# A change to a kernel

A Trainium2 kernel in Tile for eight cores. Each change is traced through the code before it is run; then its result is given, and at the end why.

## The inputs

From the reference program:

~~~python
kernel_name = 'mk_conv_preact_d1_conv_nchw64_bc1bca'
_drawn_inputs = setup_float32
def setup_float32(seed: int = 0):
    np.random.seed(seed)
    _w = jnp.asarray
    def _rec_inputs():
        import jax
        import jax.numpy as jnp
        _gk = jax.random.key(0)
        x = -7.109e-05 + 0.9999 * jax.random.normal(jax.random.fold_in(_gk, 1), (16, 64, 256, 256), jnp.float32)
        return x
    x = _rec_inputs()
    def _L0_conv_setup():
        import jax, jax.numpy as jnp
        import numpy as np
        EPS = 1e-08
        QMAX = 127.0
        def _act_quant(x):
            xc = jnp.clip(x, -8.0, 8.0)
            s = jnp.maximum(jnp.max(jnp.abs(jax.lax.stop_gradient(xc))), EPS) / QMAX
            x_int = jnp.clip(jnp.round(xc / s), -QMAX, QMAX)
            return xc + jax.lax.stop_gradient(x_int * s - xc)
        def _weight_quant(w):
            s = jnp.maximum(jnp.mean(jnp.abs(w), axis=(1, 2, 3), keepdims=True), EPS)
            w_q = jnp.clip(jnp.round(w / s), -1.0, 1.0)
            return w + jax.lax.stop_gradient(w_q * s - w)
        key = jax.random.key(0)
        k1, k2 = jax.random.split(key)
        x = jax.random.normal(k1, (16, 64, 256, 256), dtype=jnp.float32)
        w = jax.random.normal(k2, (64, 64, 1, 1), dtype=jnp.float32) * np.sqrt(2.0 / 64.0)
        return {'x': x, 'weight': w}
    _L0_conv_all = _L0_conv_setup()
    _L0_conv_in = {k: v for k, v in _L0_conv_all.items() if k in ('weight', )}
    del _L0_conv_all
    return {
        "x": x,
        "L0_conv_weight": _L0_conv_in["weight"],
    }
def setup_float32(seed=0):
    import zlib
    import numpy as np
    out = dict(_drawn_inputs(seed))
    spreads = {}
    factors = {}
    for name, (base, spread) in spreads.items():
        noise = np.random.default_rng([zlib.crc32(name.encode()), seed]).standard_normal(out[name].shape)
        drawn = base * np.exp(spread * noise) if base else spread * noise
        out[name] = jnp.asarray(drawn.astype(out[name].dtype))
    for name, factor in factors.items():
        out[name] = (out[name] * factor).astype(out[name].dtype)
    return out
def setup_inputs():
    return {k: jnp.asarray(v).astype(jnp.bfloat16) for k, v in setup_float32(0).items()}
~~~

## The kernel

This version passes the check below.

~~~python
from contextlib import ExitStack
import numpy as np
from concourse import mybir
from concourse.libnrt import (
    PhysicalAddress,
    get_dma_mask_from_physical,
    logical_to_physical_core_id,
)
BF = mybir.dt.bfloat16
F16 = mybir.dt.float16
F32 = mybir.dt.float32
ALU = mybir.AluOpType
ACTF = mybir.ActivationFunctionType
AX = mybir.AxisListType
CORES = 8
IMGS = 2
CS = 16
NS = 64 // CS
PC = 128 // CS
SC = 512 * CS
ST = IMGS * NS
LB = 2048
NL = SC // LB
NSUM = 256
UNIT = 512
GROUP_N = 2 * 65536
EPS_GN = 1e-5
OFFSET = 1536.0
BLOCKS = [512, 512, 1024] + [2048] * 3
MAXB = 2048
NA = [1] * 8
AENG = [["pool"] * 4] * 8
def input_shard_spec():
    return {"x": (("core_a", "core_b", "hbm"), None, None, None)}
def _peer(arm, rank):
    base = arm.logical - arm.logical % CORES
    phys = logical_to_physical_core_id(base + rank, arm.node_id_4, trn_type="TRN2")
    return PhysicalAddress.from_phys(phys, arm.node_id_4)
def _mask(src, dst):
    return get_dma_mask_from_physical(src.phys, dst.phys)
def kernel(tc, ins, outs):
    nc = tc.nc
    x, w, out = ins["x"], ins["L0_conv_weight"], outs[0]
    pid = nc.partition_id()
    groups = [list(range(CORES))]
    xin = x[:, :, :, :].rearrange("b c h w -> (b c h w)").rearrange(
        "(s p f) -> s p f", s=ST, p=128
    )
    oview = out[:, :, :, :].rearrange("b c h w -> (b c h w)").rearrange(
        "(r s p f) -> r s p f", r=CORES, s=ST, p=128
    )
    part = np.arange(128)
    gmat = (part[:, None] // (2 * PC) == part[None, :] // (2 * PC)).astype(np.float32) / GROUP_N
    ident = np.eye(128, dtype=np.float32)
    dmask = (part[:, None] % PC == np.arange(PC)[None, :]).astype(np.float32)
    cmat = nc.inline_tensor(np.concatenate([gmat, ident, dmask], axis=1).astype(np.float32), name="cmat")
    with (
        tc.sbuf_pool(name="big", bufs=1) as big,
        tc.sbuf_pool(name="cst", bufs=1) as cst,
        tc.psum_pool(name="pss", bufs=1) as pss,
        ExitStack() as stack,
        ExitStack() as p1stack,
    ):
        xt = big.tile([128, ST, SC], BF, name="xt")
        p1 = p1stack.enter_context(tc.sbuf_pool(name="p1", bufs=1))
        for s in range(ST):
            for k in range(NL):
                nc.sync.dma_start(
                    out=xt[:, s, k * LB : (k + 1) * LB], in_=xin[s, :, k * LB : (k + 1) * LB]
                )
        c32 = cst.tile([128, 256 + PC], F32, name="c32")
        nc.scalar.dma_start(out=c32[:], in_=cmat[:, :])
        wsb = cst.tile([64, 64], BF, name="wsb")
        nc.scalar.dma_start(out=wsb[:], in_=w[:, :, :, :].rearrange("o c a b -> o (c a b)"))
        g32, i32, d32 = c32[:, 0:128], c32[:, 128:256], c32[:, 256 : 256 + PC]
        gb = cst.tile([128, 128], BF, name="gb")
        nc.vector.tensor_scalar(gb[:], g32, -1.0, None, ALU.mult)
        gp = cst.tile([128, 128], BF, name="gp")
        nc.vector.tensor_copy(gp[:], g32)
        ib = cst.tile([128, 128], BF, name="ib")
        nc.vector.tensor_copy(ib[:], i32)
        ones1 = cst.tile([1, 128], F32, name="ones1")
        nc.vector.memset(ones1[:], 1.0)
        offv = cst.tile([128, 1], BF, name="offv")
        nc.vector.memset(offv[:], -OFFSET)
        wf = p1.tile([64, 64], F32, name="wf")
        nc.vector.tensor_copy(wf[:], wsb[:])
        sw = cst.tile([64, 1], F32, name="sw")
        nc.vector.tensor_reduce(sw[:], wf[:], AX.X, ALU.add, apply_absolute_value=True)
        nc.vector.tensor_scalar(sw[:], sw[:], 1.0 / 64.0, 1e-8, ALU.mult, ALU.max)
        rw = cst.tile([64, 1], F32, name="rw")
        nc.vector.reciprocal(rw[:], sw[:])
        wq = p1.tile([64, 64], F32, name="wq")
        magic = 12582912.0
        nc.vector.tensor_scalar(wq[:], wf[:], rw[:], 1.0, ALU.mult, ALU.min)
        nc.vector.tensor_scalar(wq[:], wq[:], -1.0, magic, ALU.max, ALU.add)
        nc.vector.tensor_scalar(wq[:], wq[:], -magic, sw[:], ALU.add, ALU.mult)
        wx = p1.tile([64, 64, PC], F32, name="wx")
        for k in range(PC):
            nc.vector.tensor_copy(wx[:, :, k], wq[:])
        wl = p1.tile([128, NS, 64, PC], F32, name="wl")
        for i in range(NS):
            pt = pss.tile([128, 64], F32, name="misc")
            nc.tensor.matmul(
                pt[:],
                wx[:].rearrange("o c k -> o (c k)")[:, i * 128 : (i + 1) * 128],
                i32[0:64, 0:64],
                start=True,
                stop=True,
            )
            for k in range(PC):
                nc.vector.tensor_scalar(
                    wl[:, i, :, k], pt[:], d32[:, k : k + 1], None, ALU.mult
                )
        nm = cst.tile([128, ST], F32, name="nm")
        sa = cst.tile([128, ST], F32, name="sa")
        sb = cst.tile([128, ST], F32, name="sb")
        eq = cst.tile([128, ST], F32, name="eq")
        sq = cst.tile([128, ST, 8], F32, name="sq")
        ext = cst.tile([128, ST, 2, NL], F32, name="ext")
        bm = cst.tile([128, ST, NL], F32, name="bm")
        nc.gpsimd.memset(ext[:], -3.0e38)
        nc.gpsimd.memset(bm[:], 0.0)
        jnk = p1.tile([128, LB], BF, name="jnk")
        dscr = p1.tile([128, LB], BF, name="dscr")
        rot = [p1.tile([128, LB], BF, name=f"rot{i}") for i in range(4)]
        nrot = 0
        nsum = LB // NSUM
        def sums(dst, src, mat, n, st, sp):
            for j in range(n // NSUM):
                nc.tensor.matmul(
                    dst,
                    mat[:],
                    src[:, j * NSUM : (j + 1) * NSUM],
                    start=st and j == 0,
                    stop=sp and j == n // NSUM - 1,
                )
        def streamed(s, k, eng):
            xc = xt[:, s, k * LB : (k + 1) * LB]
            sums(P[s][0], xc, gb, LB, k == 0, k == NA[s] - 1)
            for g, sign in enumerate((1.0, -1.0)):
                nc.vector.tensor_scalar(
                    dscr[:], xc, sign, -3.0e38, ALU.mult, ALU.max, accum_out=ext[:, s, g, k : k + 1]
                )
            if eng == "act":
                nc.scalar.activation(jnk[:], xc, ACTF.Square, accum_out=sq[:, s, C[s] : C[s] + 1])
                C[s] += 1
            else:
                nonlocal nrot
                d = rot[nrot % 4][:]
                nrot += 1
                nc.gpsimd.tensor_tensor(d, xc, xc, ALU.mult)
                sums(P[s][2], d, gp, LB, F[s], False)
                F[s] = False
        def centred(s, k, eng):
            nonlocal nrot
            xc = xt[:, s, k * LB : (k + 1) * LB]
            d = rot[nrot % 4][:]
            nrot += 1
            nc.scalar.activation(
                d, xc, ACTF.Square, bias=nm[:, s : s + 1], accum_out=sq[:, s, C[s] : C[s] + 1]
            )
            C[s] += 1
            nc.vector.tensor_scalar(
                d, d, 1.0, 0.0, ALU.mult, ALU.max, accum_out=bm[:, s, k : k + 1]
            )
        def means(s):
            nc.scalar.activation(jnk[:, 0:NSUM], P[s][0], ACTF.Identity, accum_out=sa[:, s : s + 1])
            nc.scalar.activation(jnk[:, 0:NSUM], P[s][1], ACTF.Identity, accum_out=sb[:, s : s + 1])
            nc.scalar.activation(
                nm[:, s : s + 1], sb[:, s : s + 1], ACTF.Identity, bias=sa[:, s : s + 1]
            )
        def close(s):
            nc.tensor.matmul(P[s][2][:, 0 : C[s]], g32, sq[:, s, 0 : C[s]], start=F[s], stop=True)
            nc.scalar.activation(jnk[:, 0:NSUM], P[s][2], ACTF.Identity, accum_out=eq[:, s : s + 1])
        P, C, F = {}, {}, {}
        def rest(s):
            means(s)
            todo = [(k, 0) for k in range(NA[s], NL)]
            return todo
        pend = []
        with tc.psum_pool(name="pst", bufs=2) as pst:
            for s in range(ST):
                t1 = pst.tile([128, 2 * NSUM], F32, name="t1")
                t2 = pst.tile([128, NSUM], F32, name="t2")
                P[s] = (t1[:, 0:NSUM], t1[:, NSUM : 2 * NSUM], t2[:])
                C[s], F[s] = 0, True
                if s:
                    pend = rest(s - 1)
                for k in range(NL):
                    if k < NA[s]:
                        streamed(s, k, AENG[s][k])
                    else:
                        sums(
                            P[s][1], xt[:, s, k * LB : (k + 1) * LB], gb, LB, k == NA[s], k == NL - 1
                        )
                    if pend:
                        kk, e = pend.pop(0)
                        centred(s - 1, kk, e)
                for kk, e in pend:
                    centred(s - 1, kk, e)
                pend = []
                if s:
                    close(s - 1)
            for kk, e in rest(ST - 1):
                centred(ST - 1, kk, e)
            close(ST - 1)
            e2 = cst.tile([128, ST, 2], F32, name="e2")
            nc.vector.tensor_reduce(e2[:], ext[:], AX.X, ALU.max)
            pm = cst.tile([128, ST], F32, name="pm")
            nc.vector.tensor_tensor(pm[:], e2[:, :, 0], nm[:], ALU.add)
            m2 = cst.tile([128, ST], F32, name="m2")
            nc.vector.tensor_tensor(m2[:], e2[:, :, 1], nm[:], ALU.subtract)
            nc.vector.tensor_tensor(m2[:], m2[:], pm[:], ALU.max)
            nc.vector.tensor_tensor(m2[:], m2[:], m2[:], ALU.mult)
            b2 = cst.tile([128, ST], F32, name="b2")
            nc.vector.tensor_reduce(b2[:], bm[:], AX.X, ALU.max)
            nc.vector.tensor_tensor(m2[:], m2[:], b2[:], ALU.max)
            var = cst.tile([128, ST], F32, name="var")
            for s in range(ST):
                nc.vector.tensor_scalar(
                    var[:, s : s + 1], nm[:, s : s + 1], NA[s] / NL, None, ALU.mult
                )
            nc.vector.scalar_tensor_tensor(var[:], sa[:], -2.0, var[:], ALU.mult, ALU.add)
            nc.vector.tensor_tensor(var[:], var[:], nm[:], ALU.mult)
            nc.vector.tensor_tensor(var[:], var[:], eq[:], ALU.add)
            nc.vector.tensor_scalar(var[:], var[:], 0.0, EPS_GN, ALU.max, ALU.add)
            rv = cst.tile([128, ST], F32, name="rv")
            nc.vector.reciprocal(rv[:], var[:])
            nc.vector.tensor_tensor(m2[:], m2[:], rv[:], ALU.mult)
            lmax = cst.tile([128, 1], F32, name="lmax")
            nc.vector.tensor_reduce(lmax[:], m2[:], AX.X, ALU.max)
        ptr = pss.tile([1, 128], F32, name="misc")
        nc.tensor.transpose(ptr[:], lmax[:], i32)
        mine = cst.tile([1, 1], F32, name="mine")
        nc.vector.tensor_reduce(mine[:], ptr[:], AX.X, ALU.max)
        every = cst.tile([1, CORES, 1], F32, name="every")
        with tc.collective(replica_groups=groups, shared_outs=[every[:]], sems=1) as cc:
            inc = cc.remote_dma_broadcast_einops(
                every[:], mine[:], remote_sem=cc.sems[0], repeat="R p c -> S p R c"
            )
            cc.wait_inc(cc.sems[0], inc, acquire=[every[:]])
        ra = cst.tile([128, ST], F32, name="ra")
        nc.scalar.activation(ra[:], rv[:], ACTF.Sqrt, scale=127.0 * 127.0)
        rb = cst.tile([128, ST], F32, name="rb")
        nc.vector.tensor_tensor(rb[:], ra[:], nm[:], ALU.mult)
        pg = pss.tile([128, CORES], F32, name="misc")
        nc.tensor.matmul(pg[:], ones1[:], every[:].rearrange("p r c -> p (r c)"), start=True, stop=True)
        g2 = cst.tile([128, 1], F32, name="g2")
        nc.vector.tensor_reduce(g2[:], pg[:], AX.X, ALU.max)
        nc.vector.tensor_scalar(g2[:], g2[:], 64.0, 1e-16, ALU.min, ALU.max)
        gmax = cst.tile([128, 1], F32, name="gmax")
        nc.scalar.activation(gmax[:], g2[:], ACTF.Sqrt)
        inv = cst.tile([128, 1], F32, name="inv")
        nc.vector.reciprocal(inv[:], gmax[:])
        av = cst.tile([128, ST], F32, name="av")
        nc.vector.tensor_scalar(av[:], ra[:], inv[:], None, ALU.mult)
        bv = cst.tile([128, ST], F32, name="bv")
        nc.vector.tensor_scalar(bv[:], rb[:], inv[:], OFFSET, ALU.mult, ALU.add)
        wb = cst.tile([128, NS, 64 * PC], BF, name="wb")
        nc.vector.tensor_scalar(
            wb[:].rearrange("p i f -> p (i f)"),
            wl[:].rearrange("p i o k -> p (i o k)"),
            gmax[:],
            1.0 / 127.0,
            ALU.mult,
            ALU.mult,
        )
        pb = pss.tile([128, NS], F32, name="misc")
        for j in range(NS):
            for i in range(NS):
                nc.tensor.matmul(
                    pb[:, j : j + 1],
                    wb[:, i, j * 128 : (j + 1) * 128],
                    offv[:],
                    start=(i == 0),
                    stop=(i == NS - 1),
                )
        bias = cst.tile([128, NS], F32, name="bias")
        nc.vector.tensor_copy(bias[:], pb[:])
        p1stack.close()
        slp = stack.enter_context(tc.sbuf_pool(name="slp", bufs=1))
        qp = stack.enter_context(tc.sbuf_pool(name="qp", bufs=2))
        slots = [slp.tile([128, 7, MAXB], BF, name=f"slot{k}") for k in range(2)]
        psu = stack.enter_context(tc.psum_pool(name="psu", bufs=2))
        rnd = 0
        for img in range(IMGS):
            c0 = 0
            for bs in BLOCKS:
                qs = []
                for u in range(0, bs, 2 * UNIT):
                    ulen = min(2 * UNIT, bs - u)
                    q = qp.tile([128, NS, 2 * UNIT], F16, name="q")
                    for i in range(NS):
                        s = img * NS + i
                        nc.vector.tensor_scalar(
                            q[:, i, 0:ulen],
                            xt[:, s, c0 + u : c0 + u + ulen],
                            av[:, s : s + 1],
                            bv[:, s : s + 1],
                            ALU.mult,
                            ALU.add,
                        )
                    nc.vector.tensor_scalar(
                        q[:, :, 0:ulen],
                        q[:, :, 0:ulen],
                        OFFSET - 127.0,
                        OFFSET + 127.0,
                        ALU.max,
                        ALU.min,
                    )
                    qs.append(q)
                for j in range(NS):
                    s = img * NS + j
                    for u in range(0, bs, 2 * UNIT):
                        ulen = min(2 * UNIT, bs - u)
                        ps = psu.tile([128, 2 * UNIT], F32, name="ps")
                        for v in range(0, ulen, UNIT):
                            o = ps[:, v : v + UNIT]
                            for i in range(NS):
                                nc.tensor.matmul(
                                    o,
                                    wb[:, i, j * 128 : (j + 1) * 128],
                                    qs[u // (2 * UNIT)][:, i, v : v + UNIT],
                                    start=(i == 0),
                                    stop=False,
                                )
                            nc.tensor.matmul(
                                o, ib[:], xt[:, s, c0 + u + v : c0 + u + v + UNIT], start=False, stop=True
                            )
                        nc.scalar.activation(
                            xt[:, s, c0 + u : c0 + u + ulen],
                            ps[:, 0:ulen],
                            ACTF.Identity,
                            bias=bias[:, j : j + 1],
                        )
                    sl = slots[rnd % 2]
                    with tc.collective(
                        replica_groups=groups, shared_outs=[sl[:]], sems=1, stream=rnd % 2, alternate_barrier_sems=True
                    ) as cc:
                        for arm in tc.SwitchCoreId([mybir.EngineType.Pool], n=256):
                            r = arm.logical % CORES
                            dst = _peer(arm, 0)
                            if r:
                                cc.remote_dma(
                                    sl[:, r - 1, 0:bs],
                                    xt[:, s, c0 : c0 + bs],
                                    remote_sem=cc.sems[0],
                                    pid=dst.pnc,
                                    routing_id=dst.rid,
                                    dma_engine_mask=_mask(arm.pa, dst),
                                )
                            else:
                                cc.wait_entry_barrier(synchronizes=[sl[:]])
                                total = sum(
                                    _mask(_peer(arm, k), dst).bit_count() for k in range(1, CORES)
                                )
                                cc.wait_inc(cc.sems[0], total, acquire=[sl[:]])
                    with tc.If(pid == 0):
                        nc.sync.dma_start(
                            out=oview[0, s, :, c0 : c0 + bs], in_=xt[:, s, c0 : c0 + bs]
                        )
                        for r in range(1, CORES):
                            nc.sync.dma_start(
                                out=oview[r, s, :, c0 : c0 + bs], in_=sl[:, r - 1, 0:bs]
                            )
                    rnd += 1
                c0 += bs
~~~

## The check

Each version is built for the chip and then run in the instruction-level simulator with its race detector on. The run must end, and the outputs must be finite and agree with the reference within bounds. A version can fail by a data race, a semaphore race, a deadlock, NaN or inf, wrong values, a read of memory that it has not written, or a refusal by the build. The simulator fills memory that was never written with NaN and refuses most reads of bytes that still belong to an earlier tile. Tile gives a tile its slot at its first write; tiles of one tag take their slots in the order in which the code first writes them, while other ready work may be reordered; a deadlock over slots is found when the kernel is built.

## Change 1, to the kernel above

~~~diff
--- before.py
+++ after.py
@@ -19,17 +19,37 @@
 PC = 128 // CS
 SC = 512 * CS
 ST = IMGS * NS
-LB = 2048
-NL = SC // LB
-NSUM = 256
+MAXSPAN = 3072
+NSUM = 128
 UNIT = 512
 GROUP_N = 2 * 65536
 EPS_GN = 1e-5
 OFFSET = 1536.0
-BLOCKS = [512, 512, 1024] + [2048] * 3
-MAXB = 2048
-NA = [1] * 8
-AENG = [["pool"] * 4] * 8
+BLOCKS = [[256, 256, 512] + [1024] * 7, [1024] * 8]
+SLOTS = 4
+SLOTC = 1024
+LEAD = 2
+LOADS = [[2048] * 4] * 7 + [[2048] * 3 + [1024, 512, 512]]
+STREAMED = [
+    [(2048, "pool"), (2048, "act")],
+    [(2048, "pool"), (1024, "pool")],
+    [(2560, "pool")],
+    [(2560, "pool")],
+    [(2560, "pool")],
+    [(2560, "pool")],
+    [(2560, "pool")],
+    [(2048, "pool"), (2048, "act")],
+]
+CENTRED = [
+    [2048, 2048],
+    [2560, 2560],
+    [2816, 2816],
+    [2816, 2816],
+    [2816, 2816],
+    [2816, 2816],
+    [2816, 2816],
+    [1536, 1536, 1024],
+]
 def input_shard_spec():
     return {"x": (("core_a", "core_b", "hbm"), None, None, None)}
 def _peer(arm, rank):
@@ -64,10 +84,10 @@
         xt = big.tile([128, ST, SC], BF, name="xt")
         p1 = p1stack.enter_context(tc.sbuf_pool(name="p1", bufs=1))
         for s in range(ST):
-            for k in range(NL):
-                nc.sync.dma_start(
-                    out=xt[:, s, k * LB : (k + 1) * LB], in_=xin[s, :, k * LB : (k + 1) * LB]
-                )
+            c0 = 0
+            for n in LOADS[s]:
+                nc.sync.dma_start(out=xt[:, s, c0 : c0 + n], in_=xin[s, :, c0 : c0 + n])
+                c0 += n
         c32 = cst.tile([128, 256 + PC], F32, name="c32")
         nc.scalar.dma_start(out=c32[:], in_=cmat[:, :])
         wsb = cst.tile([64, 64], BF, name="wsb")
@@ -95,6 +115,7 @@
         nc.vector.tensor_scalar(wq[:], wf[:], rw[:], 1.0, ALU.mult, ALU.min)
         nc.vector.tensor_scalar(wq[:], wq[:], -1.0, magic, ALU.max, ALU.add)
         nc.vector.tensor_scalar(wq[:], wq[:], -magic, sw[:], ALU.add, ALU.mult)
+        nc.vector.tensor_scalar(wq[:], wq[:], 1.0 / 127.0, None, ALU.mult)
         wx = p1.tile([64, 64, PC], F32, name="wx")
         for k in range(PC):
             nc.vector.tensor_copy(wx[:, :, k], wq[:])
@@ -112,99 +133,101 @@
                 nc.vector.tensor_scalar(
                     wl[:, i, :, k], pt[:], d32[:, k : k + 1], None, ALU.mult
                 )
+        sab = cst.tile([128, ST, 2], F32, name="sab")
         nm = cst.tile([128, ST], F32, name="nm")
-        sa = cst.tile([128, ST], F32, name="sa")
-        sb = cst.tile([128, ST], F32, name="sb")
         eq = cst.tile([128, ST], F32, name="eq")
         sq = cst.tile([128, ST, 8], F32, name="sq")
-        ext = cst.tile([128, ST, 2, NL], F32, name="ext")
-        bm = cst.tile([128, ST, NL], F32, name="bm")
+        ext = cst.tile([128, ST, 2, 4], F32, name="ext")
+        bm = cst.tile([128, ST, 4], F32, name="bm")
         nc.gpsimd.memset(ext[:], -3.0e38)
         nc.gpsimd.memset(bm[:], 0.0)
-        jnk = p1.tile([128, LB], BF, name="jnk")
-        dscr = p1.tile([128, LB], BF, name="dscr")
-        rot = [p1.tile([128, LB], BF, name=f"rot{i}") for i in range(4)]
+        jnk = p1.tile([128, MAXSPAN], BF, name="jnk")
+        dscr = p1.tile([128, MAXSPAN], BF, name="dscr")
+        rot = [p1.tile([128, MAXSPAN], BF, name=f"rot{i}") for i in range(4)]
         nrot = 0
-        nsum = LB // NSUM
+        def scratch(n):
+            nonlocal nrot
+            nrot += 1
+            return rot[nrot % 4][:, 0:n]
         def sums(dst, src, mat, n, st, sp):
-            for j in range(n // NSUM):
+            for j in range(0, n, NSUM):
                 nc.tensor.matmul(
                     dst,
                     mat[:],
-                    src[:, j * NSUM : (j + 1) * NSUM],
+                    src[:, j : j + NSUM],
                     start=st and j == 0,
-                    stop=sp and j == n // NSUM - 1,
-                )
-        def streamed(s, k, eng):
-            xc = xt[:, s, k * LB : (k + 1) * LB]
-            sums(P[s][0], xc, gb, LB, k == 0, k == NA[s] - 1)
+                    stop=sp and j + NSUM == n,
+                )
+        def streamed(s, k, c, n, eng):
+            xc = xt[:, s, c : c + n]
             for g, sign in enumerate((1.0, -1.0)):
                 nc.vector.tensor_scalar(
-                    dscr[:], xc, sign, -3.0e38, ALU.mult, ALU.max, accum_out=ext[:, s, g, k : k + 1]
+                    dscr[:, 0:n], xc, sign, -3.0e38, ALU.mult, ALU.max, accum_out=ext[:, s, g, k : k + 1]
                 )
             if eng == "act":
-                nc.scalar.activation(jnk[:], xc, ACTF.Square, accum_out=sq[:, s, C[s] : C[s] + 1])
+                nc.scalar.activation(jnk[:, 0:n], xc, ACTF.Square, accum_out=sq[:, s, C[s] : C[s] + 1])
                 C[s] += 1
             else:
-                nonlocal nrot
-                d = rot[nrot % 4][:]
-                nrot += 1
+                d = scratch(n)
                 nc.gpsimd.tensor_tensor(d, xc, xc, ALU.mult)
-                sums(P[s][2], d, gp, LB, F[s], False)
-                F[s] = False
-        def centred(s, k, eng):
-            nonlocal nrot
-            xc = xt[:, s, k * LB : (k + 1) * LB]
-            d = rot[nrot % 4][:]
-            nrot += 1
+                late.append((s, d, n))
+        def centred(s, k, c, n):
+            xc = xt[:, s, c : c + n]
+            d = scratch(n)
             nc.scalar.activation(
                 d, xc, ACTF.Square, bias=nm[:, s : s + 1], accum_out=sq[:, s, C[s] : C[s] + 1]
             )
             C[s] += 1
-            nc.vector.tensor_scalar(
-                d, d, 1.0, 0.0, ALU.mult, ALU.max, accum_out=bm[:, s, k : k + 1]
-            )
-        def means(s):
-            nc.scalar.activation(jnk[:, 0:NSUM], P[s][0], ACTF.Identity, accum_out=sa[:, s : s + 1])
-            nc.scalar.activation(jnk[:, 0:NSUM], P[s][1], ACTF.Identity, accum_out=sb[:, s : s + 1])
-            nc.scalar.activation(
-                nm[:, s : s + 1], sb[:, s : s + 1], ACTF.Identity, bias=sa[:, s : s + 1]
-            )
+            nc.vector.tensor_scalar(d, d, 1.0, 0.0, ALU.mult, ALU.max, accum_out=bm[:, s, k : k + 1])
+        def flush():
+            for s, d, n in late:
+                sums(psq[:, s, :], d, gp, n, F[s], False)
+                F[s] = False
+            late.clear()
         def close(s):
-            nc.tensor.matmul(P[s][2][:, 0 : C[s]], g32, sq[:, s, 0 : C[s]], start=F[s], stop=True)
-            nc.scalar.activation(jnk[:, 0:NSUM], P[s][2], ACTF.Identity, accum_out=eq[:, s : s + 1])
-        P, C, F = {}, {}, {}
-        def rest(s):
-            means(s)
-            todo = [(k, 0) for k in range(NA[s], NL)]
+            flush()
+            nc.tensor.matmul(psq[:, s, 0 : C[s]], g32, sq[:, s, 0 : C[s]], start=F[s], stop=True)
+        def begin_centred(s):
+            nc.vector.tensor_reduce(sab[:, s, :], P[s], AX.X, ALU.add)
+            nc.vector.tensor_tensor(nm[:, s : s + 1], sab[:, s, 0:1], sab[:, s, 1:2], ALU.add)
+            c = NA[s]
+            todo = []
+            for k, n in enumerate(CENTRED[s]):
+                todo.append((k, c, n))
+                c += n
+            assert c == SC
             return todo
-        pend = []
-        with tc.psum_pool(name="pst", bufs=2) as pst:
+        NA = [sum(n for n, _ in STREAMED[s]) for s in range(ST)]
+        P, C, F, late = {}, {}, {}, []
+        with tc.psum_pool(name="pst", bufs=2) as pst, tc.psum_pool(name="psq", bufs=1) as psqp:
+            psq = psqp.tile([128, ST, NSUM], F32, name="psq")
+            todo = []
             for s in range(ST):
-                t1 = pst.tile([128, 2 * NSUM], F32, name="t1")
-                t2 = pst.tile([128, NSUM], F32, name="t2")
-                P[s] = (t1[:, 0:NSUM], t1[:, NSUM : 2 * NSUM], t2[:])
+                t1 = pst.tile([128, 2, NSUM], F32, name="t1")
+                P[s] = t1[:]
                 C[s], F[s] = 0, True
                 if s:
-                    pend = rest(s - 1)
-                for k in range(NL):
-                    if k < NA[s]:
-                        streamed(s, k, AENG[s][k])
-                    else:
-                        sums(
-                            P[s][1], xt[:, s, k * LB : (k + 1) * LB], gb, LB, k == NA[s], k == NL - 1
-                        )
-                    if pend:
-                        kk, e = pend.pop(0)
-                        centred(s - 1, kk, e)
-                for kk, e in pend:
-                    centred(s - 1, kk, e)
-                pend = []
+                    todo = begin_centred(s - 1)
+                c = 0
+                for k, (n, eng) in enumerate(STREAMED[s]):
+                    streamed(s, k, c, n, eng)
+                    c += n
+                    if todo:
+                        centred(s - 1, *todo.pop(0))
+                for t in todo:
+                    centred(s - 1, *t)
                 if s:
+                    sums(P[s][:, 0, :], xt[:, s, 0 : NA[s]], gb, NA[s], True, True)
                     close(s - 1)
-            for kk, e in rest(ST - 1):
-                centred(ST - 1, kk, e)
+                else:
+                    sums(P[s][:, 0, :], xt[:, s, 0 : NA[s]], gb, NA[s], True, True)
+                sums(P[s][:, 1, :], xt[:, s, NA[s] : SC], gb, SC - NA[s], True, True)
+            todo = begin_centred(ST - 1)
+            nc.vector.tensor_reduce(eq[:, 0 : ST - 1], psq[:, 0 : ST - 1, :], AX.X, ALU.add)
+            for t in todo:
+                centred(ST - 1, *t)
             close(ST - 1)
+            nc.vector.tensor_reduce(eq[:, ST - 1 : ST], psq[:, ST - 1, :], AX.X, ALU.add)
             e2 = cst.tile([128, ST, 2], F32, name="e2")
             nc.vector.tensor_reduce(e2[:], ext[:], AX.X, ALU.max)
             pm = cst.tile([128, ST], F32, name="pm")
@@ -219,9 +242,9 @@
             var = cst.tile([128, ST], F32, name="var")
             for s in range(ST):
                 nc.vector.tensor_scalar(
-                    var[:, s : s + 1], nm[:, s : s + 1], NA[s] / NL, None, ALU.mult
-                )
-            nc.vector.scalar_tensor_tensor(var[:], sa[:], -2.0, var[:], ALU.mult, ALU.add)
+                    var[:, s : s + 1], nm[:, s : s + 1], NA[s] / SC, None, ALU.mult
+                )
+            nc.vector.scalar_tensor_tensor(var[:], sab[:, :, 0], -2.0, var[:], ALU.mult, ALU.add)
             nc.vector.tensor_tensor(var[:], var[:], nm[:], ALU.mult)
             nc.vector.tensor_tensor(var[:], var[:], eq[:], ALU.add)
             nc.vector.tensor_scalar(var[:], var[:], 0.0, EPS_GN, ALU.max, ALU.add)
@@ -258,14 +281,13 @@
         bv = cst.tile([128, ST], F32, name="bv")
         nc.vector.tensor_scalar(bv[:], rb[:], inv[:], OFFSET, ALU.mult, ALU.add)
         wb = cst.tile([128, NS, 64 * PC], BF, name="wb")
-        nc.vector.tensor_scalar(
-            wb[:].rearrange("p i f -> p (i f)"),
-            wl[:].rearrange("p i o k -> p (i o k)"),
-            gmax[:],
-            1.0 / 127.0,
-            ALU.mult,
-            ALU.mult,
-        )
+        for j in range(NS):
+            o = wb[:, :, j * 128 : (j + 1) * 128]
+            i_ = wl[:].rearrange("p i o k -> p i (o k)")[:, :, j * 128 : (j + 1) * 128]
+            if j % 2:
+                nc.gpsimd.tensor_scalar(o, i_, gmax[:], None, ALU.mult)
+            else:
+                nc.scalar.activation(o, i_, ACTF.Identity, scale=gmax[:])
         pb = pss.tile([128, NS], F32, name="misc")
         for j in range(NS):
             for i in range(NS):
@@ -281,88 +303,105 @@
         p1stack.close()
         slp = stack.enter_context(tc.sbuf_pool(name="slp", bufs=1))
         qp = stack.enter_context(tc.sbuf_pool(name="qp", bufs=2))
-        slots = [slp.tile([128, 7, MAXB], BF, name=f"slot{k}") for k in range(2)]
-        psu = stack.enter_context(tc.psum_pool(name="psu", bufs=2))
-        rnd = 0
+        slots = [slp.tile([128, 7, SLOTC], BF, name=f"slot{k}") for k in range(SLOTS)]
+        stp = stack.enter_context(tc.sbuf_pool(name="stp", bufs=3))
+        psu = stack.enter_context(tc.psum_pool(name="psu", bufs=3))
+        rounds = []
+        def send(s0, nj, c0, bs, src):
+            k = len(rounds)
+            sl = slots[k % SLOTS]
+            rounds.append((s0, nj, c0, bs, src))
+            with tc.collective(
+                replica_groups=groups,
+                shared_outs=[sl[:]],
+                sems=1,
+                stream=k % SLOTS,
+                alternate_barrier_sems=True,
+            ) as cc:
+                for arm in tc.SwitchCoreId([mybir.EngineType.Pool], n=256):
+                    r = arm.logical % CORES
+                    dst = _peer(arm, 0)
+                    if r:
+                        cc.remote_dma(
+                            sl[:, r - 1, 0 : nj * bs],
+                            src,
+                            remote_sem=cc.sems[0],
+                            pid=dst.pnc,
+                            routing_id=dst.rid,
+                            dma_engine_mask=_mask(arm.pa, dst),
+                        )
+                    else:
+                        cc.wait_entry_barrier(synchronizes=[sl[:]])
+                        total = sum(_mask(_peer(arm, k), dst).bit_count() for k in range(1, CORES))
+                        cc.wait_inc(cc.sems[0], total, acquire=[sl[:]])
+        def target(r, k):
+            s0, nj, c0, bs, src = rounds[k]
+            return oview[r, s0 : s0 + nj, :, c0 : c0 + bs].rearrange("j p f -> p j f")
+        def store_own(k):
+            s0, nj, c0, bs, src = rounds[k]
+            nc.sync.dma_start(out=target(0, k), in_=src.rearrange("p (j f) -> p j f", j=nj))
+        def store_slots(k):
+            s0, nj, c0, bs, src = rounds[k]
+            for r in range(1, CORES):
+                nc.sync.dma_start(
+                    out=target(r, k),
+                    in_=slots[k % SLOTS][:, r - 1, 0 : nj * bs].rearrange("p (j f) -> p j f", j=nj),
+                )
+        nstored = 0
         for img in range(IMGS):
             c0 = 0
-            for bs in BLOCKS:
-                qs = []
-                for u in range(0, bs, 2 * UNIT):
-                    ulen = min(2 * UNIT, bs - u)
-                    q = qp.tile([128, NS, 2 * UNIT], F16, name="q")
-                    for i in range(NS):
-                        s = img * NS + i
-                        nc.vector.tensor_scalar(
-                            q[:, i, 0:ulen],
-                            xt[:, s, c0 + u : c0 + u + ulen],
-                            av[:, s : s + 1],
-                            bv[:, s : s + 1],
-                            ALU.mult,
-                            ALU.add,
-                        )
+            for bs in BLOCKS[img]:
+                q = qp.tile([128, NS, SLOTC], F16, name="q")
+                for i in range(NS):
+                    s = img * NS + i
                     nc.vector.tensor_scalar(
-                        q[:, :, 0:ulen],
-                        q[:, :, 0:ulen],
-                        OFFSET - 127.0,
-                        OFFSET + 127.0,
-                        ALU.max,
-                        ALU.min,
+                        q[:, i, 0:bs],
+                        xt[:, s, c0 : c0 + bs],
+                        av[:, s : s + 1],
+                        bv[:, s : s + 1],
+                        ALU.mult,
+                        ALU.add,
                     )
-                    qs.append(q)
+                nc.vector.tensor_scalar(
+                    q[:, :, 0:bs], q[:, :, 0:bs], OFFSET - 127.0, OFFSET + 127.0, ALU.max, ALU.min
+                )
+                per = min(NS, SLOTC // bs)
                 for j in range(NS):
                     s = img * NS + j
-                    for u in range(0, bs, 2 * UNIT):
-                        ulen = min(2 * UNIT, bs - u)
-                        ps = psu.tile([128, 2 * UNIT], F32, name="ps")
-                        for v in range(0, ulen, UNIT):
-                            o = ps[:, v : v + UNIT]
-                            for i in range(NS):
-                                nc.tensor.matmul(
-                                    o,
-                                    wb[:, i, j * 128 : (j + 1) * 128],
-                                    qs[u // (2 * UNIT)][:, i, v : v + UNIT],
-                                    start=(i == 0),
-                                    stop=False,
-                                )
+                    if per > 1 and j % per == 0:
+                        stg = stp.tile([128, SLOTC], BF, name="stg")
+                    ps = psu.tile([128, 2 * UNIT], F32, name="ps")
+                    for v in range(0, bs, UNIT):
+                        n = min(UNIT, bs - v)
+                        o = ps[:, v : v + n]
+                        for i in range(NS):
                             nc.tensor.matmul(
-                                o, ib[:], xt[:, s, c0 + u + v : c0 + u + v + UNIT], start=False, stop=True
+                                o,
+                                wb[:, i, j * 128 : (j + 1) * 128],
+                                q[:, i, v : v + n],
+                                start=(i == 0),
+                                stop=False,
                             )
-                        nc.scalar.activation(
-                            xt[:, s, c0 + u : c0 + u + ulen],
-                            ps[:, 0:ulen],
-                            ACTF.Identity,
-                            bias=bias[:, j : j + 1],
+                        nc.tensor.matmul(
+                            o, ib[:], xt[:, s, c0 + v : c0 + v + n], start=False, stop=True
                         )
-                    sl = slots[rnd % 2]
-                    with tc.collective(
-                        replica_groups=groups, shared_outs=[sl[:]], sems=1, stream=rnd % 2, alternate_barrier_sems=True
-                    ) as cc:
-                        for arm in tc.SwitchCoreId([mybir.EngineType.Pool], n=256):
-                            r = arm.logical % CORES
-                            dst = _peer(arm, 0)
-                            if r:
-                                cc.remote_dma(
-                                    sl[:, r - 1, 0:bs],
-                                    xt[:, s, c0 : c0 + bs],
-                                    remote_sem=cc.sems[0],
-                                    pid=dst.pnc,
-                                    routing_id=dst.rid,
-                                    dma_engine_mask=_mask(arm.pa, dst),
-                                )
-                            else:
-                                cc.wait_entry_barrier(synchronizes=[sl[:]])
-                                total = sum(
-                                    _mask(_peer(arm, k), dst).bit_count() for k in range(1, CORES)
-                                )
-                                cc.wait_inc(cc.sems[0], total, acquire=[sl[:]])
-                    with tc.If(pid == 0):
-                        nc.sync.dma_start(
-                            out=oview[0, s, :, c0 : c0 + bs], in_=xt[:, s, c0 : c0 + bs]
-                        )
-                        for r in range(1, CORES):
-                            nc.sync.dma_start(
-                                out=oview[r, s, :, c0 : c0 + bs], in_=sl[:, r - 1, 0:bs]
-                            )
-                    rnd += 1
+                    if per > 1:
+                        dst = stg[:, (j % per) * bs : (j % per + 1) * bs]
+                    else:
+                        dst = xt[:, s, c0 : c0 + bs]
+                    if bs < SLOTC and j % 2:
+                        nc.vector.tensor_scalar(dst, ps[:, 0:bs], bias[:, j : j + 1], None, ALU.add)
+                    else:
+                        nc.scalar.activation(dst, ps[:, 0:bs], ACTF.Identity, bias=bias[:, j : j + 1])
+                    if j % per == per - 1:
+                        send(s - per + 1, per, c0, bs, stg[:, 0 : per * bs] if per > 1 else dst)
+                        with tc.If(pid == 0):
+                            store_own(len(rounds) - 1)
+                            if len(rounds) > LEAD:
+                                store_slots(nstored)
+                                nstored += 1
                 c0 += bs
+            assert c0 == SC
+        with tc.If(pid == 0):
+            for k in range(nstored, len(rounds)):
+                store_slots(k)
~~~

### Trace

1. Hunks in order.
- Constants: `LB`/`NL` give way to span lists; `NSUM` 128; `SLOTS = 4`, `SLOTC = 1024`, `LEAD = 2`.
- Loads: follow `LOADS[s]`.
- Weights: `wq` gains a factor 1/127.
- Statistics: `sab` replaces `sa`/`sb`; `jnk`, `dscr` and `rot` are 3072 wide; `scratch`, `late`, `flush` and `begin_centred` are new; one `psq` tile holds all square sums.
- Variance: reads `sab[:, :, 0]` and `NA[s] / SC`.
- `wb`: built by gpsimd and scalar.
- Output: four slots, pool `stp` with three `stg` buffers, `psu` bufs 3, grouped sends and stores that lag.

2. Span coverage. `LOADS[7]` is 6144+1024+512+512 = 8192. `STREAMED` plus `CENTRED`: s=0 is 4096+4096, s=1 is 3072+5120, s=2 to 6 are 2560+5632, s=7 is 4096+4096, all 8192. Every part divides by 128. `BLOCKS[0]` is 256+256+512+7168 = 8192. The index into `ext` reaches 1, into `bm` 2, into `sq` 3. All are in bounds.

3. Does every PSUM pool fit? `misc` takes one bank, `t1` two, `psq` 8×128×4 = 4096 bytes, so two: five in all. Later `psu` takes 3×2 and `misc` one, seven of eight. The pool fits.

4. Is a `rot` buffer reused before `flush` reads it? At s=0 the pool span takes `rot[1]` and enters `late`; nothing flushes at s=0. At s=1, `streamed(1,0)` takes `rot[2]`, `centred(0,0)` `rot[3]`, `streamed(1,1)` `rot[0]`, `centred(0,1)` `rot[1]`. Only then does `close(0)` call `flush()`. So `sums(psq[:, 0, :], ...)` reads centred squares of columns 6144 to 8191 in place of raw squares of 0 to 2047. Tile orders these accesses, so this is a value fault, not a race. With x near N(0,1) and 32768 samples per group, the two means differ by about one per cent, weighted by one quarter. At s=2 the takes are `rot[2]`, `rot[3]`, `rot[0]`, so no live entry is hit again.

5. Do the groups in `psq` keep their written bits? s=0 to 3 share one bank, 4 to 7 the other. At `close(0)` the flush issues group 0, then group 1 with `start=F[1]` True. The Trainium skill's PSUM page says such a first matmul clears the bits over the whole 2 KiB bank. The closing matmul on `psq[:, 0, 0 : C[s]]` with start False then overwrites C[0]=3 columns instead of adding. The same happens for s=1, 2, 4, 5, 6 with two columns. Group 3 escapes, since s=4 opens in the other bank; group 7 has no later opener.

6. Size of that loss: for s=1, 3072/8192 × 2/128, about 0.6 per cent of `eq`; for s=2 about 0.5. The scale moves by about 0.3 per cent, near one bf16 rounding. All columns stay finite. These faults are real but small; the bounds are not printed.

7. Are the means sound? `sums(P[s][:, 0, :], ...)` ends with stop before `P[s][:, 1, :]` starts in the same bank; the second start clears bits, not data. `tensor_reduce(sab[:, s, :], P[s], ...)` gives [128, 2]. `nm` is their sum, as before. `t1(s+1)` takes the slot of `t1(s-1)`, whose last read comes in iteration s, so no slot cycle arises.

8. Is `eq` read after its writers? The first reduce covers groups 0 to 6, closed by `close(6)`; every s has a pool span, so all 128 columns are written. The last column of `eq` follows `close(ST - 1)`. The operands are fp32 in PSUM, legal for the vector engine.

9. Operands of `wb`: `wl`, `gmax` and `wb` are all in SBUF, so gpsimd is not asked to touch PSUM. The activation takes `scale=gmax[:]`, a [128,1] pointer. The factor 1/127 is now in `wq`. The vector add of `bias` reads one PSUM tensor and a pointer scalar, also legal.

10. Slots and rounds. For bs=256, per=4 and one round of 1024 columns; bs=512 gives per=2, two rounds; bs=1024 gives four. `store_slots(0)` is issued in round 2, and slot 0 returns in round 4, so its read precedes the next shared write in the code. The last two rounds are drained at the end. `stg` returns after three groups; its `store_own` precedes. How a send's local completion releases `stg` is inside the collective and not printed.

11. SBUF after `p1stack.close()`. `xt`: 8×8192×2 = 131072. Slots: 4×7×1024×2 = 57344. `qp`: 2×4×1024×2 = 16384. `stp`: 3×1024×2 = 6144. These give 210944.

12. `cst`, each tile padded to 32 bytes: `c32` 1056, `wsb` 128, three 128×128 bf16 tiles 768, `ones1` 512, `offv`/`sw`/`rw` 96, `sab` 64, `nm` and `eq` 64, `sq` 256, `ext` 256, `bm` 128: 3328. `e2` 64, five [128,8] tiles 160, `lmax`/`mine`/`every` 96, `ra`/`rb` 64, `g2`/`gmax`/`inv` 96, `av`/`bv` 64: 3872. `wb` 4096 and `bias` 32: 8000.

13. The total is 218944 bytes. The Trainium skill's SBUF page gives 224 KiB less 16 KiB of DMA scratch, 212992 bytes. The excess is 5952 bytes. Does the same count admit the passing kernel? There the slots are 2×7×2048×2 = 57344, `qp` 16384 and `cst` 8000, with no `stp`: 212800, which fits by 192 bytes. The count agrees with the passing code, and the new 6144 bytes of `stp` break it. Every one of these pools is open at once, since only `p1` closed. The earlier phase, 131072+8000+47616 = 186688, fits.

14. Weighing. The space refusal would be met at build, before any value exists. The `rot` reuse and the cleared bits would come next, as small value errors. The doubt is whether the scratch carve-out is really reserved in full; if not, the small errors would probably stay within bounds. The forecast is that the build finds no room for `stp`.

Verdict before the run: the build refuses it (chance of passing: 32 in 100).

### Result

The version was refused by the build.

~~~text
ValueError: Not enough space for pool "stp" with 6 kb per partition, max_allocated=0 in MemoryType.SB. There was 0.03125 kb per partition left
Pool allocated at kernel.py:340
~~~

## Trying a fix

Step 13 found this: `stp` asks 6 kb (3×1024×2 = 6144 bytes) and the message leaves 0.03125 kb, 32 bytes. A repair must free 6112 bytes. `SLOTS = 3` frees 14336, and `LEAD = 2` still reads a slot before its reuse.

~~~diff
--- before.py
+++ after.py
@@ -27,5 +27,5 @@
 OFFSET = 1536.0
 BLOCKS = [[256, 256, 512] + [1024] * 7, [1024] * 8]
-SLOTS = 4
+SLOTS = 3
 SLOTC = 1024
 LEAD = 2
~~~

Three slots leave 32 + 14336 - 6144 = 8224 bytes. Round k+2 issues `store_slots(k)`, and round k+3 is the first to write that slot again, so the lag still works. The refusal hid three risks: the small errors of `eq` in steps 4 and 5 against bounds not printed, and the fourth `stg` rewriting the first one's buffer, safe only if Tile waits for the send to have read it. A pass is somewhat likelier than not. Chance of passing: 62 in 100.

The patched version stopped with an error in the simulator.

~~~text
concourse.bass_interp.WorkerFailure: Worker process crashed during simulation: 1 (exit code 1), 2 (exit code 1), 3 (exit code 1), 4 (exit code 1), 5 (exit code 1), 6 (exit code 1), 7 (exit code 1), 8 (exit code 1)
Worker 1 raised RuntimeError: I-369: start=True matmul into psq_244 clears the has_written bits of its PSUM bank on partitions 0-127 while an accumulation group is still open there (no stop=True yet): that group's next start=False matmul would overwrite its partial sums instead of accumulating
(The other workers' errors are in this exception's `raised`, and on stderr.)
~~~

### A second try, on top of the first

The run shows the space fault gone and a second one that it hid. Groups 0 to 3 of `psq` share one bank. In iteration 1 `close(0)` calls `flush()`, whose `late` holds spans of groups 0 and 1. Group 0's sums pass `False` for `sp`, so it stays open when group 1's first matmul starts with `F[1]` True. That clears the bits on partitions 0-127, as I-369 says, before group 0's closing matmul. Step 5 saw this but took it for a small loss of value. Each group has to open after the one before has closed. Flushing at the head of the next iteration supplies that, and also reads `rot[1]` before `centred(0, ...)` rewrites it, the reuse of step 4. Group 7 is flushed after the first `eq` reduce.

~~~diff
--- before.py
+++ after.py
@@ -186,5 +186,4 @@
             late.clear()
         def close(s):
-            flush()
             nc.tensor.matmul(psq[:, s, 0 : C[s]], g32, sq[:, s, 0 : C[s]], start=F[s], stop=True)
         def begin_centred(s):
@@ -208,4 +207,5 @@
                 C[s], F[s] = 0, True
                 if s:
+                    flush()
                     todo = begin_centred(s - 1)
                 c = 0
@@ -225,4 +225,5 @@
             todo = begin_centred(ST - 1)
             nc.vector.tensor_reduce(eq[:, 0 : ST - 1], psq[:, 0 : ST - 1, :], AX.X, ALU.add)
+            flush()
             for t in todo:
                 centred(ST - 1, *t)
~~~

Iteration s now opens only group s-1 and `close(s - 1)` ends it, so no start falls inside an open group. An iteration takes at most four `rot` buffers, all distinct, and each late one is read before the next takes. Both errors of `eq` go, and no memory is added. Left over are the order of the matmuls in the queue, the reuse of `stg` after a send, and the exchange with three slots, which the first try may never have reached. Chance of passing: 77 in 100.

The patched version passed the check.

The run confirms that 8224 spare bytes suffice, that no start matmul now falls inside an open group, and that the exchange with three slots and the reused `stg` pass the check; the patched version was not run on a chip. Both faults are cured. The second try's sentence that each group has to open after the one before has closed holds only for groups that share a bank and each open with start True, as these do: group 4 lies in the other bank and could open before group 3 closes. The patch gives up the fourth slot. For s of 1 and up it sums the pool squares after the end of their own iteration, no longer at its end in `close(s - 1)`; those of s = 0 are summed at the head of iteration 1, no longer at its end. Moving the flush also ends the `rot` reuse, which no run tested alone.

## Why change 1 failed

Pools open together must fit the SBUF page's 224 KiB less 16 KiB of scratch. The passing kernel has no staging pool: its results go into `xt`, and its two wider slots take the same bytes as the change's four. That protected it.

The second rule is the PSUM page's: a start matmul clears the written bits of its whole bank on the quadrants it writes, so two groups open there at once cannot both start. The passing kernel gave every s its own `t2`, and two live tiles never share a bank.

On a chip. The build refuses this version, so no program exists and nothing reaches a chip.

The trace in hindsight. The forecast was right; steps 11 to 13 decided it by adding up the pools open together.

Step 13 is false in one number and likely in another. "The excess is 5952 bytes": the message gives 6144 − 32 = 6112. The difference of 160 bytes lies either in the total of 218944, which would then be 219104, or in the limit of 212992; the message does not tell which. "fits by 192 bytes": 32 bytes were left before `stp`, and the passing kernel's printed tiles have the same sum, so likely 32 there too.

The result settles step 14's doubt over the scratch reserve. Its remark that the small errors "would probably stay within bounds" missed that the simulator refuses the cleared bits of step 5 outright, before any value is compared. The `rot` reuse of step 4 stands in the code, and no run tested it alone.

To carry over. When a change adds a staging pool beside pools that already fill SBUF, add up in bytes every pool still open at that point against 208 KiB per partition, counting `bufs` times the tile. When it gathers accumulation groups into one PSUM tile, check that no matmul with start True falls in a bank and quadrant where another group is still open.
